# A change to a kernel

A Trainium2 kernel in raw Bass. Each change is traced through the code before it is run; then its result is given, and at the end why.

## The inputs

From the reference program:

~~~python
kernel_name = 'mk_flamingo_gated_d2_seqx_r2_8e8914'
~~~

The reference program's inputs, by name, type and shape:

~~~text
x: float32 [2, 2048, 512]
ctx_1024: float32 [2, 154, 512]
mask_Bx1xSxS2_ik1: int32 [2, 1, 2048, 154]
g_xattn: float32 [2]
g_ffn: float32 [2]
L0_xattn_wq: float32 [512, 512]
L0_xattn_wk: float32 [512, 512]
L0_xattn_wv: float32 [512, 512]
L0_xattn_wo: float32 [512, 512]
L0_xattn_bq: float32 [512]
L0_xattn_bk: float32 [512]
L0_xattn_bv: float32 [512]
L0_xattn_bo: float32 [512]
L0_ffn_gate_w: float32 [512, 64]
L0_ffn_shared_gate_w: float32 [512, 1]
L0_ffn_shared_gate_up_w: float32 [512, 2048]
L0_ffn_shared_down_w: float32 [1024, 512]
L0_ffn_expert_gate_up_w: float32 [64, 512, 512]
L0_ffn_expert_down_w: float32 [64, 256, 512]
L1_xattn_wq: float32 [512, 512]
L1_xattn_wk: float32 [512, 512]
L1_xattn_wv: float32 [512, 512]
L1_ffn_W_Q: float32 [512, 512]
L1_ffn_W_K: float32 [512, 512]
L1_ffn_W_O: float32 [512, 512]
L1_ffn_W_inv: float32 [512, 512]
L1_ffn_V_fwd: float32 [8, 512, 64]
L1_ffn_W_fwd: float32 [8, 512, 64]
L1_ffn_U_fwd: float32 [8, 512, 64]
L1_ffn_b_fwd: float32 [8, 512]
L1_ffn_V_inv: float32 [8, 512, 64]
L1_ffn_W_inv_exp: float32 [8, 512, 64]
L1_ffn_U_inv: float32 [8, 512, 64]
L1_ffn_b_inv: float32 [8, 512]
L1_ffn_router_w1: float32 [512, 512]
L1_ffn_router_b1: float32 [512]
L1_ffn_router_w2: float32 [8, 512]
L1_ffn_router_b2: float32 [8]
L1_ffn_alpha_bi: float32 []
L1_ffn_expert_bias: float32 [8]
~~~

## The kernel

This version passes the check below. Parts that the changes do not touch are left out, as marked.

~~~python
from contextlib import ExitStack
import concourse.bass as bass
from concourse import mybir
F32, F16, BF16 = mybir.dt.float32, mybir.dt.float16, mybir.dt.bfloat16
U32 = mybir.dt.uint32
ALU, ACT = mybir.AluOpType, mybir.ActivationFunctionType
AX = mybir.AxisListType
P = 128
D = 512
KT = D // P
BATCH, SEQ, CTX = 2, 2048, 154
T = BATCH * SEQ
BLK = 512
TPB = BLK // P
NBB = SEQ // BLK
HEADS, HD = 16, 32
HH = HEADS // 2
REM = CTX - P
HG = P // HD
E, TOPK, CAP = 64, 8, 256
SLOTS = E * CAP
EI = 256
IS = 1024
FB = IS // P
RH, KE, RR = 512, 8, 64
KR = KE * RR
WS = 256.0
EPS = 1e-5
BIG = 65536.0
EPL = 16
class Engine:
    def __init__(self, eng, sem):
        self.eng, self.sem, self.n = eng, sem, 0
    def mark(self, ins):
        ins.then_inc(self.sem, 1)
        self.n += 1
        return (self.sem, self.n)
    def need(self, *tokens):
        for sem, value in tokens:
            self.eng.wait_ge(sem, value)
class Port:
    def __init__(self, sem):
        self.sem, self.n = sem, 0
    def mark(self, ins):
        ins.then_inc(self.sem, 16)
        self.n += 16
        return (self.sem, self.n)
class SoftPort:
    def __init__(self, sem, per_turn):
        self.sem, self.per_turn, self.n, self.base = sem, per_turn, 0, 0
    def turn(self, g):
        self.base = g * self.per_turn
    def mark(self, ins):
        ins.then_inc(self.sem, 16)
        self.n += 16
        return (self.sem, self.base + self.n)
class Ring:
    def __init__(self, bufs):
        self.bufs = bufs
        self.reset()
    def reset(self):
        self.free, self.was, self.at = [()] * len(self.bufs), [()] * len(self.bufs), 0
    def take(self):
        i = self.at % len(self.bufs)
        self.at += 1
        free = self.free[i]
        assert free is not None, "taken before its last user gave it back"
        self.was[i], self.free[i] = free, None
        return self.bufs[i], i, free
    def give(self, i, *tokens):
        self.free[i] = tokens
class Core:
    def __init__(self, nc, ctx):
        self.nc, self.ctx = nc, ctx
        self.sems, self.ports, self.soft = [], [], []
        self.engines = []
        for name, engine in (("tensor", nc.tensor), ("scalar", nc.scalar), ("vector", nc.vector),
                             ("gpsimd", nc.gpsimd), ("sync", nc.sync)):
            sem = ctx.enter_context(nc.semaphore(f"s_{name}"))
            self.engines.append(Engine(engine, sem))
            self.sems.append(sem)
        self.pe, self.act, self.vec, self.pool, self.sp = self.engines
        self.idle = ctx.enter_context(nc.sbuf_tensor("idle", [P, 2], F32))
        nc.gpsimd.memset(self.idle[:, :], 0.0)
    def port(self, name):
        sem = self.ctx.enter_context(self.nc.semaphore(name))
        self.sems.append(sem)
        self.ports.append(Port(sem))
        return self.ports[-1]
    def soft_port(self, name, per_turn):
        self.soft.append(SoftPort(self.ctx.enter_context(self.nc.semaphore(name)), per_turn))
        return self.soft[-1]
    def meet(self):
# ... lines 94 to 107 left out
            e.n = 0
        for p in self.ports + self.soft:
            p.n = 0
def split3(c, out, lhs, rhs, ks, start=True, stop=True):
    n = len(ks)
    for i, k in enumerate(ks):
        for j, (a, b) in enumerate(((0, 0), (0, 1), (1, 0))):
            mm = c.nc.tensor.matmul(out, lhs(a, k), rhs(b, k), start=start and i == 0 and j == 0,
                                    stop=stop and i == n - 1 and j == 2)
    return mm
def load_split(c, stage, port, dst, src, after=()):
    c.sp.need(*after)
    got = port.mark(c.nc.sync.dma_start(stage, src))
    c.act.need(got)
    hi = c.act.mark(c.nc.scalar.activation(dst(0), stage, ACT.Copy, scale=WS))
    c.vec.need(hi, got)
    return (c.vec.mark(c.nc.vector.scalar_tensor_tensor(dst(1), stage, WS, dst(0), ALU.mult, ALU.subtract)),)
class NormBuffers:
    def __init__(self, c, ctx, tag, banks, turned=2):
        nc = c.nc
        sb = lambda n, s, d: ctx.enter_context(nc.sbuf_tensor(f"{tag}_{n}", s, d))
        self.x = Ring([sb(f"x{i}", [P, TPB, D], F32) for i in range(3)])
        self.z = Ring([sb(f"z{i}", [P, D], F32) for i in range(2)])
        self.zs = Ring([sb(f"zs{i}", [P, 2, D], F16) for i in range(2)])
        self.zT = Ring([sb(f"zT{i}", [P, 2, KT, BLK], F16) for i in range(turned)])
        self.stats = sb("stats", [P, TPB, 6], F32)
        self.mv = sb("mv", [P, TPB, 2], F32)
        self.sd = sb("sd", [P, TPB], F32)
        self.rstd = sb("rstd", [P, TPB], F32)
        self.px = [c.port(f"{tag}_x{i}") for i in range(3)]
        self.banks = banks
    def reset(self):
        for r in (self.x, self.z, self.zs, self.zT):
            r.reset()
def load_tokens(c, nb, src, row):
    x, i, free = nb.x.take()
    c.sp.need(*free)
    got = nb.px[i].mark(c.nc.sync.dma_start(
        x[:, :, :], src[bass.ds(row, BLK), :].rearrange("(t p) d -> p t d", p=P)))
    return x, i, got
def statistics(c, K, nb, w):
    nc, x = c.nc, w["x"]
    c.vec.need(w["got"])
    for t in range(TPB):
        tok = c.vec.mark(nc.vector.bn_stats(nb.stats[:, t, :], x[:, t, :]))
    c.vec.need(tok)
    for t in range(TPB):
        tok = c.vec.mark(nc.vector.bn_aggr(nb.mv[:, t, :], nb.stats[:, t, :]))
    c.act.need(tok)
    sd = c.act.mark(nc.scalar.activation(nb.sd[:, :], nb.mv[:, :, 1], ACT.Sqrt, bias=K.eps[:, 0:1]))
    c.vec.need(sd)
    w["rstd"] = c.vec.mark(nc.vector.reciprocal(nb.rstd[:, :], nb.sd[:, :]))
    w["zT"], w["zi"], w["zT_free"] = nb.zT.take()
    w["turned"] = []
def halves(c, nb, w, t, low):
    nc = c.nc
    z, i, free = nb.z.take()
    c.vec.need(w["rstd"], *free)
    w["x_done"] = c.vec.mark(nc.vector.tensor_scalar(z[:, :], w["x"][:, t, :], nb.mv[:, t, 0:1],
                                                     nb.rstd[:, t:t + 1], ALU.subtract, ALU.mult))
    zs, j, free = nb.zs.take()
    c.act.need(w["x_done"], *free)
    hi = c.act.mark(nc.scalar.copy(zs[:, 0, :], z[:, :]))
    low.need(hi)
    lo = low.mark(low.eng.tensor_tensor(zs[:, 1, :], z[:, :], zs[:, 0, :], ALU.subtract))
    nb.z.give(i, lo)
    w["zs", t] = (zs, j, lo)
def turn_tile(c, K, nb, w, t, stored=()):
    nc = c.nc
    zs, j, lo = w["zs", t]
    bank, bi, free = nb.banks.take()
    c.pe.need(lo, *free)
    turned = bank[:, :].bitcast(F16).rearrange("p (h k n) -> p h k n", h=2, k=KT)
    for h in range(2):
        for k in range(KT):
            mm = nc.tensor.transpose(turned[:, h, k, :], zs[:, h, k * P:(k + 1) * P], K.id16[:, :])
    tp = c.pe.mark(mm)
    nb.zs.give(j, tp, *stored)
    dst = w["zT"][:, :, :, t * P:(t + 1) * P]
    e = c.act if t % 2 == 0 else c.vec
    e.need(tp, *w["zT_free"])
    out = e.mark(nc.scalar.copy(dst, turned) if t % 2 == 0 else nc.vector.tensor_copy(dst, turned))
    nb.banks.give(bi, out)
    w["turned"].append(out)
def place(h):
    return (h % HG) * (HH // HG) + h // HG
class Consts:
    pass
def constants(c, ctx, I):
    nc, K = c.nc, Consts()
    sb = lambda n, s, d: ctx.enter_context(nc.sbuf_tensor(n, s, d))
    K.id32, K.id16, K.eps = sb("id32", [P, P], F32), sb("id16", [P, P], F16), sb("eps", [P, 1], F32)
    K.gates, K.tg, K.tgw = sb("gates", [P, 4], F32), sb("tg", [P, 4], F32), sb("tgw", [P, 4], F32)
    pg = c.port("gates_in")
    tok = c.pool.mark(nc.gpsimd.memset(K.id32[:, :], 0.0))
    c.pool.need(tok)
    tok = c.pool.mark(nc.gpsimd.affine_select(out=K.id32[:, :], in_=K.id32[:, :], compare_op=ALU.not_equal,
                                              fill=1.0, base=0, pattern=[[-1, P]], channel_multiplier=1))
# ... lines 206 to 209 left out
        got = pg.mark(nc.sync.dma_start(K.gates[:, 2 * i:2 * i + 2],
                                        g.rearrange("(a n) -> a n", a=1).broadcast_to([P, 2])))
        c.sp.need(got)
    c.act.need(got)
    tok = c.act.mark(nc.scalar.activation(K.tg[:, :], K.gates[:, :], ACT.Tanh))
    c.vec.need(tok)
    c.vec.mark(nc.vector.tensor_scalar(K.tgw[:, :], K.tg[:, :], 1.0 / WS, None, ALU.mult))
    c.meet()
    return K
def attention(c, K, I, layer, src, dst, R=None, oute=None):
    nc = c.nc
    L0 = layer == 0
    with ExitStack() as ctx:
        sb = lambda n, s, d: ctx.enter_context(nc.sbuf_tensor(f"at{layer}_{n}", s, d))
        port = lambda n: c.port(f"at{layer}_{n}")
        gen = Ring([ctx.enter_context(nc.psum_tensor(f"at{layer}_g{i}", [P, 512], F32)) for i in range(2)])
        trp = Ring([ctx.enter_context(nc.psum_tensor(f"at{layer}_t{i}", [P, 512], F32)) for i in range(2)])
        S = ctx.enter_context(nc.psum_tensor(f"at{layer}_S", [P, HH, 256], F32))
        nrm = NormBuffers(c, ctx, f"at{layer}", gen, turned=1)
        wq = sb("wq", [P, 2, KT, D], F16)
        wk, wv = sb("wk", [P, KT, D], F32), sb("wv", [P, KT, D], F32)
        kctx = sb("kctx", [P, KT, CTX], F32)
        rctx = sb("rctx", [P, KT, P], F32)
        KTn = sb("KT", [P, KT, CTX], F32)
        V = sb("V", [P, HEADS, P], F32)
        VR = sb("VR", [P, KT, P], F32)
        qT = Ring([sb(f"qT{i}", [P, KT, BLK], F32) for i in range(2)])
        s = Ring([sb(f"s{i}", [P, HH, CTX], F32) for i in range(3)])
        prob = Ring([sb(f"p{i}", [P, HH * (P + HD)], F32) for i in range(2)])
        pT = Ring([sb(f"pT{i}", [P, HH + 2, BLK], F32) for i in range(2)])
        mx, sm, rs = (Ring([sb(f"{n}{i}", [P, HH], F32) for i in range(3)]) for n in ("mx", "sm", "rs"))
        pw, pk, pv, pc, pr = (port(n) for n in ("wq", "wk", "wv", "kctx", "rctx"))
        pst = [port(f"st{i}") for i in range(3)]
        wk_d, wv_d, wq_d = (I[f"L{layer}_xattn_{n}"].rearrange("(k p) m -> p k m", p=P) for n in ("wkT", "wvT", "wqT"))
        stage = qT.bufs[0]
        load_split(c, stage[:, :, :], pw, lambda h: wq[:, h, :, :], wq_d)
        pk.mark(nc.sync.dma_start(wk[:, :, :], wk_d))
        pv.mark(nc.sync.dma_start(wv[:, :, :], wv_d))
        if L0:
            wo = sb("wo", [P, 2, KT, D], F16)
            oT = Ring([sb(f"oT{i}", [P, 2, KT, BLK], F16) for i in range(1)])
            bq, bqs, bk = sb("bq", [P, KT], F32), sb("bqs", [P, KT], F32), sb("bk", [P, KT], F32)
            bv, bo, tbo = sb("bv", [P, D], F32), sb("bo", [P, D], F32), sb("tbo", [P, D], F32)
            limi = [sb(f"mi{i}", [P, TPB, CTX], mybir.dt.int32) for i in range(1)]
            lim = Ring([sb(f"lim{i}", [P, TPB, CTX], F32) for i in range(2)])
            pb, pm = port("bias"), port("mask")
            stage1 = qT.bufs[1]
            load_split(c, stage1[:, :, :], port("wo"), lambda h: wo[:, h, :, :],
                       I["L0_xattn_woT"].rearrange("(k p) m -> p k m", p=P))
            with nc.allow_non_contiguous_dma(reason="biases by head dim, once"):
                for dstb, n in ((bq, "bq"), (bk, "bk")):
# ... lines 261 to 264 left out
            c.vec.need(got)
            c.vec.mark(nc.vector.tensor_scalar(bqs[:, :], bq[:, :], HD ** -0.5, None, ALU.mult))
            c.vec.mark(nc.vector.tensor_scalar(tbo[:, :], bo[:, :], K.tg[:, 0:1], None, ALU.mult))
        else:
            oF = Ring([sb(f"oF{i}", [P, KT, BLK], F32) for i in range(1)])
        c.vec.mark(nc.vector.memset(V[:, :, :], 0.0))
        c.vec.mark(nc.vector.memset(VR[:, :, :], 0.0))
        for b in prob.bufs:
            c.pool.mark(nc.gpsimd.memset(b[:, :], 0.0))
        if not L0:
            rb = ReturnBuffers(c, ctx)
        c.meet()
        with nc.Fori(0, BATCH) as g:
            for r in (gen, trp, qT, s, prob, pT, mx, sm, rs, *((oT, lim) if L0 else (oF,))):
                r.reset()
            nrm.reset()
            if not L0:
                rb.turn(g)
            gotc = pc.mark(nc.sync.dma_start(kctx[:, :, :], I["ctxT"][bass.ds(g, 1), :, :]
# ... lines 284 to 286 left out
            blocks = {}
            def load(b):
                row = g * SEQ + b * BLK
                x, xi, got = load_tokens(c, nrm, src, row)
                w = blocks[b] = dict(x=x, xi=xi, got=got, row=row, tile=g * (SEQ // P) + b * TPB)
                if L0:
                    c.sp.need(*mask_free[0])
                    w["mask"] = pm.mark(nc.sync.dma_start(limi[0][:, :, :], I["mask"][bass.ds(row, BLK), :]
                                                          .rearrange("(t p) n -> p t n", p=P)))
            mask_free = [()]
            def limits(b):
                l, li, free = lim.take()
                c.vec.need(blocks[b]["mask"], *free)
                a = c.vec.mark(nc.vector.tensor_scalar(l[:, :, :], limi[0][:, :, :], 0.0, None, ALU.not_equal))
                mask_free[0] = (a,)
                c.vec.need(a)
                a = c.vec.mark(nc.vector.tensor_scalar(l[:, :, :], l[:, :, :], 1e30, -1e30, ALU.mult, ALU.add))
                c.vec.need(a)
                a = c.vec.mark(nc.vector.tensor_scalar(l[:, :, :], l[:, :, :], 100.0, None, ALU.add))
                blocks[b]["m"] = (l, li, a)
            def gather_returns_begin(b):
                begin_returns(c, R, rb, blocks[b])
            def gather_returns(b, t):
                gather_tile(c, rb, oute, blocks[b], t)
            def add_returns(b, t):
                add_tile(c, rb, blocks[b], t)
            def stats(b):
                statistics(c, K, nrm, blocks[b])
            def turn_z(b, t):
                turn_tile(c, K, nrm, blocks[b], t)
            def prepare(b, t):
                w = blocks[b]
                halves(c, nrm, w, t, c.vec)
                w["x_ready"] = w["x_done"]
                if L0:
                    c.pool.need(w["x_done"])
                    w["x_ready"] = c.pool.mark(nc.gpsimd.tensor_tensor(w["x"][:, t, :], w["x"][:, t, :],
                                                                       tbo[:, :], ALU.add))
            def project(b):
                w = blocks[b]
                q, qi, free = qT.take()
                c.act.need(*free)
                c.pe.need(*w["turned"])
                for m in range(KT):
                    bank, bi, free = gen.take()
                    c.pe.need(*free)
                    mm = split3(c, bank[:, :], lambda h, k: wq[:, h, k, m * P:(m + 1) * P],
                                lambda h, k: w["zT"][:, h, k, :], range(KT))
                    tok = c.pe.mark(mm)
                    c.act.need(tok)
                    sc = HD ** -0.5 / WS
                    if L0:
                        out = c.act.mark(nc.scalar.activation(q[:, m, :], bank[:, :], ACT.Identity,
                                                              bias=bqs[:, m:m + 1], scale=sc))
                    else:
                        out = c.act.mark(nc.scalar.activation(q[:, m, :], bank[:, :], ACT.Copy, scale=sc))
                    gen.give(bi, out)
                nrm.zT.give(w["zi"], tok)
                w["q"], w["qi"], w["q_ready"] = q, qi, out
            score_free = [()]
            def scores(b, u, t):
                w = blocks[b]
                c.pe.need(w["q_ready"], *score_free[0])
                for h in range(HH):
                    o, m = HD * (h % HG), 2 * u + h // HG
                    mm = nc.tensor.matmul(S[:, place(h), 0:CTX], w["q"][o:o + HD, m, t * P:(t + 1) * P],
                                          KTn[o:o + HD, m, :], start=True, stop=True)
                tok = c.pe.mark(mm)
                if (u, t) == (1, TPB - 1):
                    qT.give(w["qi"], tok)
                sb_, si, free = s.take()
                c.vec.need(*free)
                mxb, mi, free = mx.take()
                c.vec.need(*free)
                smb, smi, free = sm.take()
                c.vec.need(*free)
                rsb, ri, free = rs.take()
                c.vec.need(*free)
                c.vec.need(tok)
                if L0:
                    l, li, lt = w["m"]
                    c.vec.need(lt)
                    a = c.vec.mark(nc.vector.scalar_tensor_tensor(
                        sb_[:, :, :], S[:, :, 0:CTX], -100.0,
                        l[:, t:t + 1, :].broadcast_to([P, HH, CTX]), ALU.max, ALU.min))
                    score_free[0] = (a,)
                    if (u, t) == (1, TPB - 1):
                        lim.give(li, a)
                    c.vec.need(a)
                    top = c.vec.mark(nc.vector.tensor_reduce(mxb[:, :], sb_[:, :, :], AX.X, ALU.max))
                    c.pool.need(top)
                    sub = c.pool.mark(nc.gpsimd.tensor_tensor(
                        sb_[:, :, :], sb_[:, :, :], mxb[:, :, None].broadcast_to([P, HH, CTX]), ALU.subtract))
                else:
                    top = c.vec.mark(nc.vector.tensor_reduce(mxb[:, :], S[:, :, 0:CTX], AX.X, ALU.max))
                    c.vec.need(top)
                    sub = c.vec.mark(nc.vector.tensor_tensor(
                        sb_[:, :, :], S[:, :, 0:CTX], mxb[:, :, None].broadcast_to([P, HH, CTX]), ALU.subtract))
                    score_free[0] = (sub,)
                mx.give(mi, sub)
                return dict(b=b, u=u, t=t, s=sb_, si=si, sm=smb, smi=smi, rs=rsb, ri=ri, sub=sub)
            def exponentials(v):
                c.act.need(v["sub"])
                v["ex"] = c.act.mark(nc.scalar.activation(v["s"][:, :, :], v["s"][:, :, :], ACT.Exp))
            def probabilities(v):
# ... lines 392 to 400 left out
                c.pool.need(r)
                main = pb_[:, 0:HH * P].rearrange("p (h n) -> p h n", h=HH)
                rem = pb_[:, HH * P:].rearrange("p (j r n) -> p r j n", r=HG, n=HD)
                srem = sb_[:, :, P:CTX].rearrange("p (r j) n -> p r j n", r=HG)
                rrem = rsb[:, :].rearrange("p (r j) -> p r j", r=HG)[:, :, :, None]
                nc.gpsimd.tensor_tensor(main, sb_[:, :, 0:P], rsb[:, :, None].broadcast_to([P, HH, P]), ALU.mult)
                tok = c.pool.mark(nc.gpsimd.tensor_tensor(rem[:, :, :, 0:REM], srem,
                                                          rrem.broadcast_to([P, HG, HH // HG, REM]), ALU.mult))
                s.give(v["si"], tok)
                rs.give(v["ri"], tok)
                v["p_ready"] = tok
            def turn(v):
                w, u, t = blocks[v["b"]], v["u"], v["t"]
                if t == 0:
                    w["pT", u] = (*pT.take(), [])
                ptb, _, pT_free, outs = w["pT", u]
                c.pe.need(v["p_ready"])
                for j0 in range(0, HH + 2, 4):
                    n = min(4, HH + 2 - j0)
                    bank, bi, free = trp.take()
                    c.pe.need(*free)
                    for j in range(n):
                        mm = nc.tensor.transpose(bank[:, j * P:(j + 1) * P],
                                                 v["p"][:, (j0 + j) * P:(j0 + j + 1) * P], K.id32[:, :])
                    tok = c.pe.mark(mm)
                    e = c.vec if j0 == 8 else c.act
                    e.need(tok, *pT_free)
                    dst_ = ptb[:, j0:j0 + n, t * P:(t + 1) * P]
                    srcb = bank[:, 0:n * P].rearrange("p (j n) -> p j n", j=n)
                    out = e.mark(nc.vector.tensor_copy(dst_, srcb) if j0 == 8 else nc.scalar.copy(dst_, srcb))
                    trp.give(bi, out)
                    outs.append(out)
                prob.give(v["pi"], tok)
            def values(b, u):
                w = blocks[b]
                ptb, pti, _, ready = w["pT", u]
                c.pe.need(*ready)
                if u == 0:
                    w["o"], w["oi"], free = (oT if L0 else oF).take()
                    c.act.need(*free)
                    c.vec.need(*(oT if L0 else oF).was[w["oi"]])
                    w["o_ready"] = []
                for gi in range(2):
                    grp = 2 * u + gi
                    bank, bi, free = gen.take()
                    c.pe.need(*free)
                    for j in range(HG):
                        nc.tensor.matmul(bank[:, :], V[:, grp * HG + j, :],
                                         ptb[:, place(gi * HG + j), :],
                                         start=(j == 0), stop=False)
                    tok = c.pe.mark(nc.tensor.matmul(bank[:, :], VR[:, grp, :], ptb[:, HH + gi, :],
                                                     start=False, stop=True))
                    c.act.need(tok)
                    if L0:
                        hi = c.act.mark(nc.scalar.copy(w["o"][:, 0, grp, :], bank[:, :]))
                        c.vec.need(hi)
                        out = c.vec.mark(nc.vector.tensor_tensor(w["o"][:, 1, grp, :], bank[:, :],
                                                                 w["o"][:, 0, grp, :], ALU.subtract))
                    else:
                        out = c.act.mark(nc.scalar.copy(w["o"][:, grp, :], bank[:, :]))
                    gen.give(bi, out)
                    w["o_ready"].append(out)
                pT.give(pti, tok)
            def finish(b, tiles):
                w = blocks[b]
                x, xi = w["x"], w["xi"]
                c.pe.need(*w["o_ready"])
                for t in tiles:
                    bank, bi, free = gen.take()
                    c.pe.need(*free)
                    if L0:
                        mm = split3(c, bank[:, :], lambda h, k: w["o"][:, h, k, t * P:(t + 1) * P],
                                    lambda h, k: wo[:, h, k, :], range(KT))
                    else:
                        for k in range(KT):
                            mm = nc.tensor.transpose(bank[:, k * P:(k + 1) * P],
                                                     w["o"][:, k, t * P:(t + 1) * P], K.id32[:, :])
                    tok = c.pe.mark(mm)
                    c.vec.need(tok, w["x_ready"])
                    out = c.vec.mark(nc.vector.scalar_tensor_tensor(
                        x[:, t, :], bank[:, :], K.tgw[:, 0:1] if L0 else K.tg[:, 1:2], x[:, t, :],
                        ALU.mult, ALU.add))
                    gen.give(bi, out)
                if TPB - 1 not in tiles:
                    return
                (oT if L0 else oF).give(w["oi"], tok)
                c.sp.need(out)
                st = pst[xi].mark(nc.sync.dma_start(
                    dst[bass.ds(w["row"], BLK), :].rearrange("(t p) d -> p t d", p=P), x[:, :, :]))
                nrm.x.give(xi, st)
            load(0)
            c.pe.need(gotc, gotr)
            kv = []
            for m in range(KT):
                bank, bi, free = gen.take()
                c.pe.need(*free)
                for k in range(KT):
                    mm = nc.tensor.matmul(bank[:, 0:CTX], wk[:, k, m * P:(m + 1) * P], kctx[:, k, :],
                                          start=(k == 0), stop=(k == KT - 1))
                tok = c.pe.mark(mm)
                c.vec.need(tok)
                if L0:
                    out = c.vec.mark(nc.vector.tensor_scalar(KTn[:, m, :], bank[:, 0:CTX], bk[:, m:m + 1],
                                                             None, ALU.add))
                else:
                    out = c.vec.mark(nc.vector.tensor_copy(KTn[:, m, :], bank[:, 0:CTX]))
                gen.give(bi, out)
            for rem in range(2):
                bank, bi, free = gen.take()
                c.pe.need(*free)
                for k in range(KT):
                    mm = nc.tensor.matmul(bank[:, :], rctx[:, k, :] if rem else kctx[:, k, 0:P], wv[:, k, :],
                                          start=(k == 0), stop=(k == KT - 1))
                tok = c.pe.mark(mm)
                c.vec.need(tok)
                for h in range(HG):
                    rows = slice(HD * h, HD * h + HD) if rem else slice(0, P)
                    o = (VR[rows, :, HD * h:HD * h + HD] if rem else
                         V[:, :, :].rearrange("p (g h) n -> p g h n", h=HG)[:, :, h, HD * h:HD * h + HD])
                    i_ = bank[:, :].rearrange("p (g h n) -> p g h n", g=KT, h=HG)[rows, :, h, :]
                    if L0:
                        b_ = bv[:, :].rearrange("p (g h n) -> p g h n", g=KT, h=HG)[rows, :, h, :]
                        out = c.vec.mark(nc.vector.tensor_tensor(o, i_, b_, ALU.add))
                    else:
                        out = c.vec.mark(nc.vector.tensor_copy(o, i_))
                gen.give(bi, out)
            c.pe.need(out)
            UPB = 2 * TPB
            units = [(b, u, t) for b in range(NBB) for u in range(2) for t in range(TPB)]
            tasks = {n: [] for n in range(-1, len(units) + 8)}
            def plan(n, f, *args):
                tasks[max(n, -1)].append((f, args))
            for b in range(NBB):
                n = b * UPB
                if b:
                    plan(n - (8 if L0 else 10), load, b)
                if L0:
                    plan(n - 6, limits, b)
                else:
                    plan(n - 10, gather_returns_begin, b)
                    for t in range(TPB):
                        plan(n - 10 + t + t // 2, gather_returns, b, t)
                        plan(n - 8 + t + t // 2, add_returns, b, t)
                plan(n - 3, stats, b)
                for t in range(TPB):
                    plan(n - 3 + t // 2, prepare, b, t)
                    plan(n - 2 + t // 2, turn_z, b, t)
                plan(n - 1, project, b)
                for u in range(2):
                    plan(n + TPB * (u + 1) + 3, values, b, u)
                for t in range(2):
                    plan(n + UPB + 4 + t, finish, b, range(2 * t, 2 * t + 2))
            for f, args in tasks[-1]:
                f(*args)
            v = {}
            for n in range(len(units) + 8):
                if n - 3 in v:
                    turn(v[n - 3])
                if n - 2 in v:
                    probabilities(v[n - 2])
                if n < len(units):
                    v[n] = scores(*units[n])
                if n - 1 in v:
                    exponentials(v[n - 1])
                for f, args in tasks[n]:
                    f(*args)
            c.meet()
class Routing:
    def __init__(self, nc, ctx):
        sb = lambda n, s, d: ctx.enter_context(nc.sbuf_tensor(n, s, d))
        self.slots = sb("slots", [P, T // P, TOPK], U32)
        self.weights = sb("weights", [P, T // P, TOPK], F32)
def shared_and_route(c, K, I, R, src, dst, zrows, ids):
    nc = c.nc
    with ExitStack() as ctx:
        sb = lambda n, s, d: ctx.enter_context(nc.sbuf_tensor(f"sh_{n}", s, d))
        port = lambda n: c.port(f"sh_{n}")
        ps = lambda n, s: ctx.enter_context(nc.psum_tensor(f"sh_{n}", s, F32))
        gen = Ring([ps(f"g{i}", [P, 512]) for i in range(3)])
        gu = Ring([ps(f"gu{i}", [P, 2, 512]) for i in range(2)])
        LG = ps("LG", [P, TPB, E + 1])
        nrm = NormBuffers(c, ctx, "sh", gen)
        wgu, wdn = sb("wgu", [P, 2, KT, 2 * IS], F16), sb("wdn", [P, 2, FB, D], F16)
        wgt = sb("wgt", [P, 2, KT, E + 1], F16)
        actT = sb("actT", [P, 2, FB, BLK], F16)
        act32 = Ring([sb(f"a{i}", [P, BLK], F32) for i in range(2)])
        silu = Ring([sb(f"si{i}", [P, BLK], F32) for i in range(2)])
        stage = nrm.x.bufs
        pw, pst, pz, psc = port("w"), [port(f"st{i}") for i in range(3)], port("z"), [c.soft_port(f"sh_sc{i}", 16 * TPB * TOPK * NBB // 2) for i in range(2)]
        pzs = [port(f"zs{i}") for i in range(2)]
        tri, ones = sb("tri", [P, P], BF16), sb("ones", [P, P], BF16)
        one32 = sb("one32", [P, P], F32)
# ... lines 593 to 597 left out
        M = sb("M", [P, TPB, E], BF16)
# ... lines 599 to 608 left out
        for n in range(4):
            st = stage[n % 2]
            last = load_split(c, st[:, :, :], pw, lambda h: wgu[:, h, :, n * 512:(n + 1) * 512],
                              wgu_d[:, :, n * 512:(n + 1) * 512], after=last)
        for n in range(2):
# ... lines 614 to 634 left out
        with nc.Fori(0, BATCH) as g:
            for r in (gen, gu, act32, silu, tokb, slotu):
                r.reset()
            nrm.reset()
            for q in psc:
                q.turn(g)
            blocks, held = {}, dict(route=(), scat=(), actT=(), LG=(), pos=())
            def load(b):
                row = g * SEQ + b * BLK
                x, xi, got = load_tokens(c, nrm, src, row)
                blocks[b] = dict(x=x, xi=xi, got=got, row=row)
            def keep_rows(b, t):
                w = blocks[b]
                halves(c, nrm, w, t, c.vec)
                zs, j, lo = w["zs", t]
                c.sp.need(lo)
                w["stored", t] = pzs[j].mark(nc.sync.dma_start(
                    zrows[bass.ds(w["row"] + t * P, P), :], zs[:, :, :].rearrange("p h d -> p (h d)")))
            def turn_rows(b, t):
                turn_tile(c, K, nrm, blocks[b], t, stored=(blocks[b]["stored", t],))
            def logits(b):
                w = blocks[b]
                c.pe.need(*w["turned"], *held["LG"])
                for t in range(TPB):
                    mm = split3(c, LG[:, t, :], lambda h, k: w["zT"][:, h, k, t * P:(t + 1) * P],
                                lambda h, k: wgt[:, h, k, :], range(KT))
                w["logits"] = c.pe.mark(mm)
            def choose(b):
# ... lines 663 to 667 left out
                a = c.vec.mark(v.tensor_tensor(ex[:, :, :], LG[:, :, 0:E], mx[:, :, None].broadcast_to([P, TPB, E]),
                                               ALU.subtract))
                c.act.need(a, w["logits"])
                e1 = c.act.mark(nc.scalar.activation(ex[:, :, :], ex[:, :, :], ACT.Exp, scale=1.0 / WS))
                e2 = c.act.mark(nc.scalar.activation(sg[:, :], LG[:, :, E], ACT.Exp, scale=-1.0 / WS))
                held["LG"] = (a, e2)
                c.vec.need(e1)
# ... lines 675 to 694 left out
            def positions(b):
# ... lines 696 to 700 left out
                for t in range(TPB):
                    nc.tensor.matmul(pos[:, t, :], ones[:, :], countb[:, :], start=True, stop=False)
                    for t2 in range(t):
                        nc.tensor.matmul(pos[:, t, :], ones[:, :], M[:, t2, :], start=False, stop=False)
                    mm = nc.tensor.matmul(pos[:, t, :], tri[:, :], M[:, t, :], start=False, stop=True)
                tok = c.pe.mark(mm)
                v = nc.vector
# ... lines 708 to 743 left out
                for t in range(TPB):
                    for j in range(TOPK):
                        s_ = psc[si].mark(nc.gpsimd.indirect_dma_start(
                            ids, bass.IndirectOffsetOnAxis(su[:, t, j:j + 1], 0), tk[:, t:t + 1], None,
                            bounds_check=SLOTS - 1, oob_is_err=False))
                slotu.give(si, s_)
                tokb.give(ti, s_)
            def up(b, f):
# ... lines 752 to 754 left out
                for j in range(2):
                    o = j * IS + f * P
                    mm = split3(c, bank[:, j, :], lambda h, k: wgu[:, h, k, o:o + P],
                                lambda h, k: w["zT"][:, h, k, :], range(KT))
                tok = c.pe.mark(mm)
                si_, sii, free = silu.take()
                c.act.need(*free)
                c.act.need(tok)
                s_ = c.act.mark(nc.scalar.activation(si_[:, :], bank[:, 0, :], ACT.Silu, scale=1.0 / WS))
                a_, ai, free = act32.take()
                c.vec.need(*free)
                c.vec.need(s_, tok)
                a = c.vec.mark(nc.vector.scalar_tensor_tensor(a_[:, :], bank[:, 1, :], 1.0 / WS, si_[:, :],
                                                              ALU.mult, ALU.mult))
                gu.give(bi, s_, a)
# ... lines 770 to 775 left out
            def low(b):
                a_, ai, hi, f = blocks[b]["a"]
                c.vec.need(hi)
                lo = c.vec.mark(nc.vector.tensor_tensor(actT[:, 1, f, :], a_[:, :], actT[:, 0, f, :], ALU.subtract))
                act32.give(ai, lo)
                blocks[b]["lo"] = lo
# ... lines 782 to 829 left out
def experts(c, K, I, zrows, ids, oute):
    nc = c.nc
    with ExitStack() as ctx:
        sb = lambda n, s, d: ctx.enter_context(nc.sbuf_tensor(f"ex_{n}", s, d))
        port = lambda n: c.port(f"ex_{n}")
        ps = lambda n, s: ctx.enter_context(nc.psum_tensor(f"ex_{n}", s, F32))
        NS = CAP // P
        EK = EI // P
# ... lines 838 to 852 left out
        px, po, pi = [c.soft_port(f"ex_x{i}", 16 * EPL * NS // 4) for i in range(4)], [port(f"o{i}") for i in range(2)], port("ids")
        got = pi.mark(nc.sync.dma_start(rows[:, :], ids.rearrange("(r n) a -> r (n a)", r=P)))
        c.pe.need(got)
        bank, _, free = tr.take()
        c.pe.need(*free)
        tok = c.pe.mark(nc.tensor.transpose(bank[:, 0:P], rows[:, :], K.id32[:, :]))
# ... lines 859 to 861 left out
        with nc.Fori(0, E // EPL) as g:
# ... lines 863 to 929 left out
            def up(e):
                q = ex[e]
                bank, bi, free = gu.take()
                c.pe.need(*q["xTr"], *q["w1r"], *free)
                for f in range(2 * EK):
                    mm = split3(c, bank[:, f // EK, (f % EK) * CAP:(f % EK + 1) * CAP],
                                lambda h, k: q["w1"][:, h, k, f * P:(f + 1) * P],
                                lambda h, k: q["xT"][:, h, k, :], range(KT))
                q["up"] = tok = c.pe.mark(mm)
                w1.give(q["j1"], tok)
                xT.give(q["xti"], tok)
                q["bank"], q["bi"] = bank, bi
            def activate(e):
# ... lines 943 to 945 left out
                G, U = (q["bank"][:, j, :].rearrange("p (k n) -> p k n", k=EK) for j in range(2))
# ... lines 947 to 1002 left out
class ReturnBuffers:
    def __init__(self, c, ctx):
        nc = c.nc
        sb = lambda n, s, d: ctx.enter_context(nc.sbuf_tensor(f"rt_{n}", s, d))
        self.rows = Ring([sb(f"g{i}", [P, TOPK, D], F32) for i in range(2)])
        self.slots, self.weights = sb("at", [P, TPB, TOPK], U32), sb("w", [P, TPB, TOPK], F32)
        self.ports = [c.soft_port(f"rt_p{i}", 16 * TOPK * TPB * NBB // 2) for i in range(2)]
        for b in self.rows.bufs:
            c.vec.mark(nc.vector.memset(b[:, :, :], 0.0))
    def turn(self, g):
        self.rows.reset()
        self.gathered, self.added = (), ()
        for q in self.ports:
            q.turn(g)
def begin_returns(c, R, rb, w):
    nc = c.nc
    c.vec.need(*rb.gathered, *rb.added)
    w["slots"] = c.vec.mark(nc.vector.tensor_copy(rb.slots[:, :, :], R.slots[:, bass.ds(w["tile"], TPB), :]))
    w["weights"] = c.vec.mark(nc.vector.tensor_copy(rb.weights[:, :, :], R.weights[:, bass.ds(w["tile"], TPB), :]))
def gather_tile(c, rb, oute, w, t):
    buf, bi, free = rb.rows.take()
    c.pool.need(w["slots"], *free)
    for k in range(TOPK):
        tok = rb.ports[bi].mark(c.nc.gpsimd.indirect_dma_start(
            buf[:, k, :], None, oute, bass.IndirectOffsetOnAxis(rb.slots[:, t, k:k + 1], 0),
            bounds_check=SLOTS - 1, oob_is_err=False))
    rb.gathered = (tok,)
    w["rows", t] = (buf, bi, tok)
def add_tile(c, rb, w, t):
    x = w["x"]
    buf, bi, tok = w["rows", t]
    c.vec.need(w["got"], w["weights"], tok)
    for k in range(TOPK):
        a = c.vec.mark(c.nc.vector.scalar_tensor_tensor(x[:, t, :], buf[:, k, :], rb.weights[:, t, k:k + 1],
                                                        x[:, t, :], ALU.mult, ALU.add))
        c.vec.need(a)
    rb.rows.give(bi, a)
    rb.added = (a,)
def fused_experts(c, K, I, src, dst):
    nc = c.nc
    PS = 1.0 / 64.0
    with ExitStack() as ctx:
        sb = lambda n, s, d: ctx.enter_context(nc.sbuf_tensor(f"fe_{n}", s, d))
        port = lambda n: c.port(f"fe_{n}")
        ps = lambda n, s: ctx.enter_context(nc.psum_tensor(f"fe_{n}", s, F32))
        gen = Ring([ps(f"g{i}", [P, 512]) for i in range(2)])
        trio = Ring([ps(f"p{i}", [P, 3, 512]) for i in range(2)])
        nrm = NormBuffers(c, ctx, "fe", gen)
        NJ = 2 * KR // P
# ... lines 1052 to 1069 left out
        pst = [port(f"st{i}") for i in range(3)]
# ... lines 1071 to 1073 left out
        bufs = [*nrm.x.bufs, h32.bufs[1], cz.bufs[0], cz.bufs[1], h32.bufs[0]]
        wq, wk, winv = bufs[0:3]
# ... lines 1076 to 1088 left out
        def fetch(name):
            b, i, free = xs.take()
            c.sp.need(*free)
            return b, i, pl[3 + i].mark(nc.sync.dma_start(b[:, :, :], view(name)))
# ... lines 1093 to 1121 left out
        tok, _ = chain(wq, (q1,), f, (), out16=lambda h, m: router[0][:, h, m, :])
# ... lines 1123 to 1135 left out
        bank, bi, free = gen.take()
# ... lines 1137 to 1139 left out
        tok = c.pe.mark(mm)
        c.act.need(tok)
        hi = c.act.mark(nc.scalar.activation(bo[:, 0, :], bank[0:2 * KE, :], ACT.Copy, scale=WS * PS))
# ... lines 1143 to 1162 left out
        with nc.Fori(0, BATCH) as g:
# ... lines 1164 to 1166 left out
            blocks, held = {}, dict(czs=(), prod=(), lg=())
            def load(b):
                row_ = g * SEQ + b * BLK
                x, xi, got = load_tokens(c, nrm, src, row_)
                blocks[b] = dict(x=x, xi=xi, got=got, row=row_)
# ... lines 1172 to 1186 left out
            def halve(b):
                w = blocks[b]
                c.act.need(w["scan"], *held["czs"])
                for k in range(KT):
                    hi = c.act.mark(nc.scalar.copy(czs[:, 0, k, :], w["cz"][:, k, :]))
                    c.pool.need(hi)
                    w["czs"] = c.pool.mark(nc.gpsimd.tensor_tensor(czs[:, 1, k, :], w["cz"][:, k, :],
                                                                   czs[:, 0, k, :], ALU.subtract))
                w["cz_used"] = (w["czs"],)
# ... lines 1196 to 1289 left out
            def weigh(b, j):
# ... lines 1291 to 1308 left out
                w["lo"] = lo
            def finish(b):
                w = blocks[b]
                x = w["x"]
                c.pe.need(w["lo"])
                for t in range(TPB):
                    ts_ = slice(t * P, (t + 1) * P)
                    bank, bi, free = gen.take()
                    c.pe.need(*free)
                    split3(c, bank[:, :], lambda h, j: prodT[:, h, j, ts_], lambda h, j: up[:, h, j, :], range(NJ),
                           stop=False)
                    mm = split3(c, bank[:, :], lambda h, k: w["wT"][:, h, ts_], lambda h, k: bo[:, h, :], [0],
                                start=False)
                    tok = c.pe.mark(mm)
                    c.vec.need(tok)
                    n_ = b * TPB + t
                    out = c.vec.mark(nc.vector.scalar_tensor_tensor(x[:, t, :], bank[:, :], nf[:, n_:n_ + 1],
                                                                    x[:, t, :], ALU.mult, ALU.add))
                    gen.give(bi, out)
                held["prod"] = (tok,)
                wT.give(w["wi"], tok)
                c.sp.need(out)
                st = pst[w["xi"]].mark(nc.sync.dma_start(
                    dst[bass.ds(w["row"], BLK), :].rearrange("(t p) d -> p t d", p=P), x[:, :, :]))
                nrm.x.give(w["xi"], st)
# ... lines 1334 to 1363 left out
def program(nc, I, out):
    scratch = lambda n, s, d: nc.dram_tensor(n, s, d, kind="Internal").ap()
# ... lines 1366 to 1368 left out
    with ExitStack() as ctx:
        c = Core(nc, ctx)
        K = constants(c, ctx, I)
        R = Routing(nc, ctx)
# ... lines 1373 to 1375 left out
        attention(c, K, I, 1, xp, x3, R=R, oute=oute)
# ... lines 1377 to 1403 left out
def kernel(**inputs):
    import concourse.bacc as _bacc
    from concourse.bass_utils import run_bass_kernel_spmd as _run
    nc = _bacc.Bacc("TRN2", target_bir_lowering=False, num_devices=1)
    arrays = layout(inputs)
    I = {n: nc.dram_tensor(n, v.shape, mybir.dt.from_np(v.dtype), kind="ExternalInput").ap()
         for n, v in arrays.items()}
    out = nc.dram_tensor("out", (T, D), F32, kind="ExternalOutput").ap()
    program(nc, I, out)
    r = _run(nc, [arrays], core_ids=[0])
    return r.results[0]["out"].reshape(BATCH, SEQ, D)
~~~

## The check

Each version is built for the chip and then run in the instruction-level simulator with its race detector on. The run must end, and the outputs must be finite and agree with the reference within bounds. A version can fail by a data race, a semaphore race, a deadlock, NaN or inf, wrong values, a read of memory that it has not written, or a refusal by the build. The simulator fills memory that was never written with NaN and refuses most reads of bytes that still belong to an earlier tile. The race detector takes semaphore waits and drains, with what follows from them, as order. Queue order serves between TensorE's matmuls and transposes, except in the row-tile case below; on another engine it does not order a compute instruction's write after an earlier compute instruction's read, whatever the distance. It also counts as data races, when nothing orders them, two engines on one PSUM bank and 32-partition quadrant, reads included; two matmuls from different row tiles of one tiling mode into one bank and quadrant; and two Pool instructions in which different Q7 cores both read or both write the same 16 partitions, the cores being counted from each operand's start partition. A wait on an engine's compute instruction covers its earlier compute instructions. Most reads of SBUF or PSUM bytes last written under another tensor's name are refused, padding included.

## Change 1, to the kernel above

~~~diff
--- before.py
+++ after.py
@@ -123,10 +123,10 @@
     c.vec.need(hi, got)
     return (c.vec.mark(c.nc.vector.scalar_tensor_tensor(dst(1), stage, WS, dst(0), ALU.mult, ALU.subtract)),)
 class NormBuffers:
-    def __init__(self, c, ctx, tag, banks, turned=2):
+    def __init__(self, c, ctx, tag, banks, turned=2, nx=3):
         nc = c.nc
         sb = lambda n, s, d: ctx.enter_context(nc.sbuf_tensor(f"{tag}_{n}", s, d))
-        self.x = Ring([sb(f"x{i}", [P, TPB, D], F32) for i in range(3)])
+        self.x = Ring([sb(f"x{i}", [P, TPB, D], F32) for i in range(nx)])
         self.z = Ring([sb(f"z{i}", [P, D], F32) for i in range(2)])
         self.zs = Ring([sb(f"zs{i}", [P, 2, D], F16) for i in range(2)])
         self.zT = Ring([sb(f"zT{i}", [P, 2, KT, BLK], F16) for i in range(turned)])
@@ -134,7 +134,7 @@
         self.mv = sb("mv", [P, TPB, 2], F32)
         self.sd = sb("sd", [P, TPB], F32)
         self.rstd = sb("rstd", [P, TPB], F32)
-        self.px = [c.port(f"{tag}_x{i}") for i in range(3)]
+        self.px = [c.port(f"{tag}_x{i}") for i in range(nx)]
         self.banks = banks
     def reset(self):
         for r in (self.x, self.z, self.zs, self.zT):
@@ -225,7 +225,7 @@
         gen = Ring([ctx.enter_context(nc.psum_tensor(f"at{layer}_g{i}", [P, 512], F32)) for i in range(2)])
         trp = Ring([ctx.enter_context(nc.psum_tensor(f"at{layer}_t{i}", [P, 512], F32)) for i in range(2)])
         S = ctx.enter_context(nc.psum_tensor(f"at{layer}_S", [P, HH, 256], F32))
-        nrm = NormBuffers(c, ctx, f"at{layer}", gen, turned=1)
+        nrm = NormBuffers(c, ctx, f"at{layer}", gen, turned=1, nx=4 if L0 else 3)
         wq = sb("wq", [P, 2, KT, D], F16)
         wk, wv = sb("wk", [P, KT, D], F32), sb("wv", [P, KT, D], F32)
         kctx = sb("kctx", [P, KT, CTX], F32)
@@ -239,7 +239,7 @@
         pT = Ring([sb(f"pT{i}", [P, HH + 2, BLK], F32) for i in range(2)])
         mx, sm, rs = (Ring([sb(f"{n}{i}", [P, HH], F32) for i in range(3)]) for n in ("mx", "sm", "rs"))
         pw, pk, pv, pc, pr = (port(n) for n in ("wq", "wk", "wv", "kctx", "rctx"))
-        pst = [port(f"st{i}") for i in range(3)]
+        pst = [port(f"st{i}") for i in range(len(nrm.x.bufs))]
         wk_d, wv_d, wq_d = (I[f"L{layer}_xattn_{n}"].rearrange("(k p) m -> p k m", p=P) for n in ("wkT", "wvT", "wqT"))
         stage = qT.bufs[0]
         load_split(c, stage[:, :, :], pw, lambda h: wq[:, h, :, :], wq_d)
@@ -322,27 +322,28 @@
                     c.pool.need(w["x_done"])
                     w["x_ready"] = c.pool.mark(nc.gpsimd.tensor_tensor(w["x"][:, t, :], w["x"][:, t, :],
                                                                        tbo[:, :], ALU.add))
-            def project(b):
-                w = blocks[b]
-                q, qi, free = qT.take()
-                c.act.need(*free)
-                c.pe.need(*w["turned"])
-                for m in range(KT):
-                    bank, bi, free = gen.take()
-                    c.pe.need(*free)
-                    mm = split3(c, bank[:, :], lambda h, k: wq[:, h, k, m * P:(m + 1) * P],
-                                lambda h, k: w["zT"][:, h, k, :], range(KT))
-                    tok = c.pe.mark(mm)
-                    c.act.need(tok)
-                    sc = HD ** -0.5 / WS
-                    if L0:
-                        out = c.act.mark(nc.scalar.activation(q[:, m, :], bank[:, :], ACT.Identity,
-                                                              bias=bqs[:, m:m + 1], scale=sc))
-                    else:
-                        out = c.act.mark(nc.scalar.activation(q[:, m, :], bank[:, :], ACT.Copy, scale=sc))
-                    gen.give(bi, out)
-                nrm.zT.give(w["zi"], tok)
-                w["q"], w["qi"], w["q_ready"] = q, qi, out
+            def project(b, m):
+                w = blocks[b]
+                if m == 0:
+                    w["q"], w["qi"], free = qT.take()
+                    c.act.need(*free)
+                    c.pe.need(*w["turned"])
+                bank, bi, free = gen.take()
+                c.pe.need(*free)
+                mm = split3(c, bank[:, :], lambda h, k: wq[:, h, k, m * P:(m + 1) * P],
+                            lambda h, k: w["zT"][:, h, k, :], range(KT))
+                tok = c.pe.mark(mm)
+                c.act.need(tok)
+                sc = HD ** -0.5 / WS
+                if L0:
+                    out = c.act.mark(nc.scalar.activation(w["q"][:, m, :], bank[:, :], ACT.Identity,
+                                                          bias=bqs[:, m:m + 1], scale=sc))
+                else:
+                    out = c.act.mark(nc.scalar.activation(w["q"][:, m, :], bank[:, :], ACT.Copy, scale=sc))
+                gen.give(bi, out)
+                w["q_ready"] = out
+                if m == KT - 1:
+                    nrm.zT.give(w["zi"], tok)
             score_free = [()]
             def scores(b, u, t):
                 w = blocks[b]
@@ -431,36 +432,36 @@
                     trp.give(bi, out)
                     outs.append(out)
                 prob.give(v["pi"], tok)
-            def values(b, u):
+            def values(b, u, gi):
                 w = blocks[b]
                 ptb, pti, _, ready = w["pT", u]
                 c.pe.need(*ready)
-                if u == 0:
+                if (u, gi) == (0, 0):
                     w["o"], w["oi"], free = (oT if L0 else oF).take()
                     c.act.need(*free)
                     c.vec.need(*(oT if L0 else oF).was[w["oi"]])
                     w["o_ready"] = []
-                for gi in range(2):
-                    grp = 2 * u + gi
-                    bank, bi, free = gen.take()
-                    c.pe.need(*free)
-                    for j in range(HG):
-                        nc.tensor.matmul(bank[:, :], V[:, grp * HG + j, :],
-                                         ptb[:, place(gi * HG + j), :],
-                                         start=(j == 0), stop=False)
-                    tok = c.pe.mark(nc.tensor.matmul(bank[:, :], VR[:, grp, :], ptb[:, HH + gi, :],
-                                                     start=False, stop=True))
-                    c.act.need(tok)
-                    if L0:
-                        hi = c.act.mark(nc.scalar.copy(w["o"][:, 0, grp, :], bank[:, :]))
-                        c.vec.need(hi)
-                        out = c.vec.mark(nc.vector.tensor_tensor(w["o"][:, 1, grp, :], bank[:, :],
-                                                                 w["o"][:, 0, grp, :], ALU.subtract))
-                    else:
-                        out = c.act.mark(nc.scalar.copy(w["o"][:, grp, :], bank[:, :]))
-                    gen.give(bi, out)
-                    w["o_ready"].append(out)
-                pT.give(pti, tok)
+                grp = 2 * u + gi
+                bank, bi, free = gen.take()
+                c.pe.need(*free)
+                for j in range(HG):
+                    nc.tensor.matmul(bank[:, :], V[:, grp * HG + j, :],
+                                     ptb[:, place(gi * HG + j), :],
+                                     start=(j == 0), stop=False)
+                tok = c.pe.mark(nc.tensor.matmul(bank[:, :], VR[:, grp, :], ptb[:, HH + gi, :],
+                                                 start=False, stop=True))
+                c.act.need(tok)
+                if L0:
+                    hi = c.act.mark(nc.scalar.copy(w["o"][:, 0, grp, :], bank[:, :]))
+                    c.vec.need(hi)
+                    out = c.vec.mark(nc.vector.tensor_tensor(w["o"][:, 1, grp, :], bank[:, :],
+                                                             w["o"][:, 0, grp, :], ALU.subtract))
+                else:
+                    out = c.act.mark(nc.scalar.copy(w["o"][:, grp, :], bank[:, :]))
+                gen.give(bi, out)
+                w["o_ready"].append(out)
+                if gi == 1:
+                    pT.give(pti, tok)
             def finish(b, tiles):
                 w = blocks[b]
                 x, xi = w["x"], w["xi"]
@@ -527,33 +528,37 @@
             c.pe.need(out)
             UPB = 2 * TPB
             units = [(b, u, t) for b in range(NBB) for u in range(2) for t in range(TPB)]
-            tasks = {n: [] for n in range(-1, len(units) + 8)}
+            steps = len(units) + 9
+            tasks = {n: [] for n in range(-1, steps)}
             def plan(n, f, *args):
                 tasks[max(n, -1)].append((f, args))
             for b in range(NBB):
                 n = b * UPB
                 if b:
-                    plan(n - (8 if L0 else 10), load, b)
+                    plan(n - (15 if L0 else 10), load, b)
                 if L0:
-                    plan(n - 6, limits, b)
+                    plan(n - 7, limits, b)
                 else:
                     plan(n - 10, gather_returns_begin, b)
                     for t in range(TPB):
-                        plan(n - 10 + t + t // 2, gather_returns, b, t)
-                        plan(n - 8 + t + t // 2, add_returns, b, t)
-                plan(n - 3, stats, b)
+                        plan(n + (-10, -9, -7, -6)[t], gather_returns, b, t)
+                        plan(n + (-8, -7, -6, -5)[t], add_returns, b, t)
+                early = 6 if L0 else 0
+                plan(n - 5 - early, stats, b)
                 for t in range(TPB):
-                    plan(n - 3 + t // 2, prepare, b, t)
-                    plan(n - 2 + t // 2, turn_z, b, t)
-                plan(n - 1, project, b)
+                    plan(n - 4 + t // 2 - early, prepare, b, t)
+                    plan(n - 3 + t // 2 - early, turn_z, b, t)
+                for m in range(KT):
+                    plan(n + ((-8, -7, -6, -5) if L0 else (-2, -2, -1, -1))[m], project, b, m)
                 for u in range(2):
-                    plan(n + TPB * (u + 1) + 3, values, b, u)
-                for t in range(2):
-                    plan(n + UPB + 4 + t, finish, b, range(2 * t, 2 * t + 2))
+                    for gi in range(2):
+                        plan(n + TPB * (u + 1) + 3 + gi, values, b, u, gi)
+                for t in range(TPB):
+                    plan(n + UPB + 5 + (min(t, 2) if L0 else 0), finish, b, [t])
             for f, args in tasks[-1]:
                 f(*args)
             v = {}
-            for n in range(len(units) + 8):
+            for n in range(steps):
                 if n - 3 in v:
                     turn(v[n - 3])
                 if n - 2 in v:
~~~

### Trace

**Step 1. The hunks.**
- `NormBuffers.__init__` gains `nx=3`. It sizes ring `x` and the port list `px`.
- `attention` passes `nx=4 if L0 else 3`: one more `[P, 4, 512]` F32 buffer (8192 bytes per partition) and one more port, layer 0 only. `pst` becomes `len(nrm.x.bufs)` ports.
- `project(b)` becomes `project(b, m)`. It touches `qT`, `gen`, `zT`, `w["q_ready"]`.
- `values(b, u)` becomes `values(b, u, gi)`. It touches `oT`/`oF`, `gen`, `pT`, `o_ready`.
- The plan: `steps = 41`, and new offsets for `load`, `limits`, `add_returns`, `stats`, `prepare`, `turn_z`, `project`, `values` and `finish`.

**Step 2. Space.** Does a fourth x fit in layer 0? Bytes per partition:
- norm buffers: x 32768, z 4096, zs 4096, zT 8192, small ones 160, giving 49312.
- wq 8192, wk and wv 16384, kctx 2464, rctx 2048, KT 2464, V 8192, VR 2048, giving 91104.
- qT 16384, s 14784, prob 10240, pT 40960, mx/sm/rs 288, giving 173760.
- wo 8192, oT 8192, bq/bqs/bk 48, bv/bo/tbo 6144, limi 2464, lim 4928, giving 203728.
- outer: idle 8, id32 512, id16 256, eps 4, gates 48, Routing 2048, giving 206604.

The Trainium skill's SBUF page gives about 208 KiB usable, which is 212992. Layer 1 lacks the 29968 bytes of layer 0 extras and the fourth x, but has oF 8192 and return buffers 32768 + 256, giving 209660. That unchanged layer is already larger than the new layer 0, so the space closes. The two added semaphores are far from the 256 on the core, of which some are reserved, in the printed ports.

**Step 3. Layer 0 step table.** With n = 8b, and all values below -1 clamped to -1:
- load: b1 -1, b2 1, b3 9. limits: -1, 1, 9, 17.
- stats: -1, -1, 5, 13.
- prepare: b1 all at -1; b2 6, 6, 7, 7; b3 14, 14, 15, 15.
- turn_z: b1 -1, -1, 0, 0; b2 7, 7, 8, 8; b3 15, 15, 16, 16.
- project: b1 0 to 3; b2 8 to 11; b3 16 to 19.
- values: 8b + 7, 8, 11, 12. finish: 8b + 13, 14, 15, 15.

The largest is 24 + 15 = 39, and the dictionary reaches 40. No task is lost or raises a KeyError.

**Step 4. The mask buffer.** `limi` is single. Can `load(b+1)` overwrite it before `limits(b)` reads it? At -1, `limits(0)` is planned in b=0's pass, before `load(1)`. At step 1, `limits(1)` is planned in b=1's pass and `load(2)` in b=2's; at 9 the same for 2 and 3. So `mask_free[0] = (a,)` is always the newest reader when `c.sp.need(*mask_free[0])` is emitted. Moving `limits` to n-7 keeps this pairing. The `lim` ring (2): slot 0 is given in scores at step 7 and taken at 9; slot 1 is given at 15 and taken at 17.

**Step 5. x and its ports, layer 0.** Four blocks take slots 0 to 3, each once per turn. `pst[xi]` has index 3 available. The DMA fills all of x3 before `c.vec.need(w["got"])`. Reuse in the next turn lies behind `c.meet()`, whose body is left out; the printed Core puts every new port in `self.ports`.

**Step 6. zT, z and zs.** zT is single. It is taken by stats(0), given by `project(0, 3)` still inside task -1, and taken by stats(1) planned after it. It is given at 3 and taken at 5, then given at 11 and taken at 13. zs has two: at -1 for b=1 the order is prep0, turn0, prep1, turn1, prep2, prep3, and the turns of 2 and 3 follow at step 0. At step 7 the list is turn0, turn1, prep2, prep3. No take meets a `None`.

Are single `mv` and `rstd` overwritten while halves(0, 3) reads them? The Vector queue has passed `low.need(hi)`, and ACT issued hi only after `w["x_done"]`. The bn_aggr of block 1 follows that, so the reads are finished. For `stats`, `c.vec.need(sd)` follows ACT's wait on the last bn_aggr, which closes its write after read. The next `sd` write waits for a Vector token later than the reciprocal.

**Step 7. project split.** Only m=0 waits for qT's free token on ACT and for `turned` on PE; later pieces sit behind those waits on the same queues. Are all four turns emitted by m=0? At step 8, turn_z(2,2) and turn_z(2,3) are planned ahead of `project(2, 0)`; at step 0 likewise for block 1. qT: block 2 takes slot 0 at 8, given by unit 7 at step 7; block 3 takes slot 1 at 16, given at 15. Scores of block 1 start at 8 and project(1,3) is at 3, so `q_ready` is the fourth activation, covering the earlier three. The zT give comes with m=3's token, which covers the earlier matmuls.

**Step 8. values and pT.** turn(b,u,3) runs at 8b+4u+6 and values gi=0 at 8b+4u+7, so `ready` has every output. pT is given at 8b+4u+8; the same slot is taken at 8b+4u+11. In layer 0 `c.vec.need(hi)` still keeps Vector off the bank until ACT has read it, and the bank is given with Vector's token. PE needs that token at the next take.

**Step 9. oT and finish.** oT is single: block 0 takes at 7, and finish(0,[3]) is at 15, the same step as values(1,0,0). Which goes first? finish is planned in b=0's pass, values in b=1's, so the give precedes the take. ACT waits on `free`, Vector on `was`, both the last finish matmul. finish starts at 13, after values gi=1 at 12. `x_ready` is then the Pool add for tile 3, whose wait covers the earlier Pool adds. The store follows `c.sp.need(out)` of tile 3, covering all four Vector updates.

**Step 10. Layer 1.** load(3) at 14 needs x slot 0; finish(0, ·) runs wholly at 13, so `nrm.x.give` came first. Project at n-2, n-2, n-1, n-1 ends before the scores at n; turns 2 and 3 at n-2 are listed ahead of it. stats at 3, 11, 19 take zT after project at -1, 7, 15. oF: given at 13, taken at 15.

Return rows (2 slots), b=1: gather0 and gather1 at -1, add0 at 0, add1 then gather2 at 1, add2 then gather3 at 2, add3 at 3. gather2 reuses slot 0 after add0, gather3 slot 1 after add1. stats(1) at 3 is listed after add3; both are on Vector and each add is followed by `c.vec.need(a)`. begin_returns(2) at 6 waits on gathered and added, and each earlier gather was waited for by its add. The port counts per turn are unchanged.

**Step 11. Deadlock and PSUM.** Every wait names a token of an instruction emitted earlier, so no cycle can arise over in-order queues. gen is taken and given inside each call, so splitting leaves no bank held between tasks. S and trp use is unchanged.

**Step 12. Weighing.** No fault was met. The riskiest new access is the mask DMA of the much earlier `load(b+1)` into the single `limi`, closed by planning `limits(b)` before it in the same step. Next is the same-step oT reuse at 15, closed by plan order and by `c.act.need(*free)`. The left-out `meet` is the remaining uncertainty. The forecast is that the version passes.

Verdict before the run: it passes the check (chance of passing: 92 in 100).

### Result

The version passed the check.

## Why change 1 passed

A near version failed with a data race:

~~~text
RaceCondition: Single-core race (core 0)
WRITE(at0_zT0) without proper synchronization with prior op READ(at0_zT0) which is PE instruction #167, but this WRITE is only synchronized with PE instructions through #164.
Prior Instruction I-605 :  PE Matmult out=[dt.float32@at0_g1_set:[[512, 128], [1, 512]]] in=[dt.float16@at0_zT0_set:[[4096, 128], [1, 512]], dt.float16@at0_wq_set+2176:[[4096, 128], [1, 128]]] start_tensor_calc=False stop_tensor_calc=False tile_size=(128, 128) tile_position=(0, 0) 
[cut]
~~~

From that version to this one:

~~~diff
--- before.py
+++ after.py
@@ -536,5 +536,5 @@
                 n = b * UPB
                 if b:
-                    plan(n - (12 if L0 else 10), load, b)
+                    plan(n - (15 if L0 else 10), load, b)
                 if L0:
                     plan(n - 7, limits, b)
@@ -544,5 +544,5 @@
                         plan(n + (-10, -9, -7, -6)[t], gather_returns, b, t)
                         plan(n + (-8, -7, -6, -5)[t], add_returns, b, t)
-                early = 5 if L0 else 0
+                early = 6 if L0 else 0
                 plan(n - 5 - early, stats, b)
                 for t in range(TPB):
~~~

With `project` split, only its `m == 0` call waits, by `c.pe.need(*w["turned"])`, and that list holds only the turns already emitted. So all four `turn_z` calls must come before `project(b, 0)`. With `early = 6`, turns 2 and 3 of block b land at step n-8, ahead of `project` in the same list.

With `early = 5` they land at n-7, after `project(b, 0)` at n-8 and before `project(b, 1)`, which does not wait on `turned`, only on its bank. Block 1 fits the message. Counting PE instructions, 24 for keys and values, 32 and 48 for block 0, 16 and 12 for block 1 at step 0, 16 in two score units and 16 transposes make 164. The third matmul of `project(1, 1)` is then #167. It reads half 1 of `wq` at column 128, which is offset 2176, into `at0_g1`.

The write is likely tile 3's Vector copy, which waits only for its transposes (#164) and the old `zT_free`. The bank wait covers tile 2's copy, since that used `at0_g1`, but not tile 3's in the other bank. `project(b, 0)` would also have read columns of tiles 2 and 3 before they were turned.

The rule comes from the code and the check: a wait on an engine's compute instruction covers that instruction and the engine's earlier compute instructions, not later ones.

On a chip. No chip run of this version is shown, and a pass in the simulator leaves that open.

The trace in hindsight. The forecast was right. Step 7 decided it: it asked whether all four turns are emitted by `m=0` and found turn_z(2,2) and turn_z(2,3) ahead of `project(2, 0)` at step 8, and likewise for block 1. The recounted totals of 206604 and 209660 bytes and the step table agree with the code. Step 12 ranked the mask buffer and `oT` as riskiest, while the near run failed on the `zT` order that step 7 had closed. Steps 5 and 12 rested on the left-out body of `meet`; the pass settles that doubt for the simulator.

To carry over. When a task is split into pieces planned at different steps and only the first piece waits on a list of tokens, check that every producer is emitted before that first piece, counting the offsets for a block that is not clamped to the start.
